# Source of the squared K and Q projections used for the norm bounds in the context projection and the query projection

A Trainium2 kernel in raw Bass, reviewed for correctness before it was run.

## The reference

~~~python
import numpy as np
import jax
import jax.numpy as jnp
def _softmax(x, axis=-1):
    return jax.nn.softmax(x, axis=axis)
def _gelu(x):
    return jax.nn.gelu(x, approximate=True)
def _silu(x):
    return jax.nn.silu(x)
def _sigmoid(x):
    return jax.nn.sigmoid(x)
def _layernorm(x, axis=-1, eps=1e-05):
    m = jnp.mean(x, axis=axis, keepdims=True)
    v = jnp.var(x, axis=axis, keepdims=True)
    return (x - m) / jnp.sqrt(v + eps)
def _scatter_add(tgt, idx, src, axis=0):
    return tgt.at[idx].add(src)
def _segment_sum(src, seg, n):
    return jax.ops.segment_sum(src, seg, n)
kernel_name = 'mk_decoder_preln_d1_seqx_r2_4a93a6'
def setup_inputs(seed: int=0):
    np.random.seed(seed)
    _w = jnp.asarray
    def _rec_inputs():
        import jax
        import jax.numpy as jnp
        _rk = jax.random.key(seed)
        x = 7.22e-05 + 1 * jax.random.normal(jax.random.fold_in(_rk, 1), (2, 1024, 512), jnp.float32)
        _lenS = 1024 - jax.random.randint(jax.random.fold_in(_rk, 7), (2,), 0, max(1, 1024 // 4) + 1, jnp.int32)
        _lenS2 = 2048 - jax.random.randint(jax.random.fold_in(_rk, 8), (2,), 0, max(1, 2048 // 4) + 1, jnp.int32)
        _ctx_1024P = jax.random.normal(jax.random.fold_in(_rk, 11), (2, 16, 512), jnp.float32)
        _ctx_1024c = jax.random.dirichlet(jax.random.fold_in(_rk, 511), 0.3 * jnp.ones((16,), jnp.float32), (2, 2048))
        _ctx_1024t = jnp.einsum('bsk,bkd->bsd', _ctx_1024c, _ctx_1024P)
        _ctx_1024t = _ctx_1024t * jax.lax.rsqrt(jnp.mean(jnp.square(_ctx_1024t)) + 1e-12) * 0.953939
        ctx_1024 = 4.13588e-05 + 0.999923 * (_ctx_1024t + 0.3 * jax.random.normal(jax.random.fold_in(_rk, 611), (2, 2048, 512), jnp.float32))
        _validS = jnp.arange(1024)[None, :] < _lenS[:, None]
        _validS2 = jnp.arange(2048)[None, :] < _lenS2[:, None]
        _causal = jnp.tril(jnp.ones((1024, 1024), dtype=bool))
        mask_BxSxS2_if1 = jnp.where(jnp.ones((2, 1024, 2048), dtype=bool), 1, 0).astype(jnp.int32)
        return (x, ctx_1024, mask_BxSxS2_if1)
    x, ctx_1024, mask_BxSxS2_if1 = _rec_inputs()
    def _L0_attn_setup():
        import jax, jax.numpy as jnp
        import numpy as np
        B, N, DIM = (2, 1024, 512)
        H, DH = (16, 64)
        EPS = 1e-12
        def _l2norm(t):
            n = jnp.sqrt(jnp.sum(t * t, axis=-1, keepdims=True))
            return t / jnp.maximum(n, EPS)
        key = jax.random.key(seed)
        ks = jax.random.split(key, 8)
        inner = H * DH
        s = 0.02
        return {'x': jax.random.normal(ks[0], (B, N, DIM), dtype=jnp.float32), 'Wq': jax.random.normal(ks[1], (inner, DIM), dtype=jnp.float32) * s, 'Wk': jax.random.normal(ks[2], (inner, DIM), dtype=jnp.float32) * s, 'Wv': jax.random.normal(ks[3], (inner, DIM), dtype=jnp.float32) * s, 'Wo': jax.random.normal(ks[4], (DIM, inner), dtype=jnp.float32) * s, 'bo': jnp.zeros((DIM,), dtype=jnp.float32), 'q_scale': jnp.ones((H, 1, DH), dtype=jnp.float32), 'k_scale': jnp.ones((H, 1, DH), dtype=jnp.float32)}
    _L0_attn_all = _L0_attn_setup()
    _L0_attn_in = {k: v for k, v in _L0_attn_all.items() if k in ('Wq', 'Wk', 'Wv', 'Wo', 'bo', 'q_scale', 'k_scale')}
    del _L0_attn_all
    def _L0_xattn_setup():
        import jax, jax.numpy as jnp
        import numpy as np
        N_HEAD = 16
        D_MODEL = 512
        D_K = D_MODEL // N_HEAD
        NEG = -1000000000.0
        key = jax.random.key(seed)
        ks = jax.random.split(key, 7)
        B, L = (4, 1024)
        q = jax.random.normal(ks[0], (B, L, D_MODEL), dtype=jnp.float32)
        k = jax.random.normal(ks[1], (B, L, D_MODEL), dtype=jnp.float32)
        v = jax.random.normal(ks[2], (B, L, D_MODEL), dtype=jnp.float32)
        mask = jnp.ones((B, L, L), dtype=jnp.int32)
        s = 1.0 / np.sqrt(D_MODEL)
        w_q = jax.random.normal(ks[3], (D_MODEL, D_MODEL), dtype=jnp.float32) * s
        w_k = jax.random.normal(ks[4], (D_MODEL, D_MODEL), dtype=jnp.float32) * s
        w_v = jax.random.normal(ks[5], (D_MODEL, D_MODEL), dtype=jnp.float32) * s
        w_o = jax.random.normal(ks[6], (D_MODEL, D_MODEL), dtype=jnp.float32) * s
        return {'q': q, 'k': k, 'v': v, 'w_q': w_q, 'w_k': w_k, 'w_v': w_v, 'w_o': w_o, 'mask': mask}
    _L0_xattn_all = _L0_xattn_setup()
    _L0_xattn_in = {k: v for k, v in _L0_xattn_all.items() if k in ('w_q', 'w_k', 'w_v', 'w_o')}
    del _L0_xattn_all
    def _L0_ffn_setup():
        import jax, jax.numpy as jnp
        import numpy as np
        D_MODEL = 512
        M = 64
        INNER = 16
        key = jax.random.key(seed)
        ks = jax.random.split(key, 9)
        def init(k, shape, fan_in):
            bound = 1.0 / np.sqrt(fan_in)
            return jax.random.uniform(k, shape, jnp.float32, -bound, bound)
        x = jax.random.normal(ks[0], (16, 2048, D_MODEL), dtype=jnp.float32)
        Win = init(ks[1], (D_MODEL, M), D_MODEL)
        bin_ = init(ks[2], (M,), D_MODEL)
        W1 = init(ks[3], (M, INNER), 1)
        b1 = init(ks[4], (M, INNER), 1)
        W2 = init(ks[5], (M, INNER), INNER)
        b2 = init(ks[6], (M,), INNER)
        Wout = init(ks[7], (M, D_MODEL), M)
        bout = init(ks[8], (D_MODEL,), M)
        return {'x': x, 'Win': Win, 'bin_': bin_, 'W1': W1, 'b1': b1, 'W2': W2, 'b2': b2, 'Wout': Wout, 'bout': bout}
    _L0_ffn_all = _L0_ffn_setup()
    _L0_ffn_in = {k: v for k, v in _L0_ffn_all.items() if k in ('Win', 'bin_', 'W1', 'b1', 'W2', 'b2', 'Wout', 'bout')}
    del _L0_ffn_all
    return {'x': x, 'ctx_1024': ctx_1024, 'mask_BxSxS2_if1': mask_BxSxS2_if1, 'L0_attn_Wq': _L0_attn_in['Wq'], 'L0_attn_Wk': _L0_attn_in['Wk'], 'L0_attn_Wv': _L0_attn_in['Wv'], 'L0_attn_Wo': _L0_attn_in['Wo'], 'L0_attn_bo': _L0_attn_in['bo'], 'L0_attn_q_scale': _L0_attn_in['q_scale'], 'L0_attn_k_scale': _L0_attn_in['k_scale'], 'L0_xattn_w_q': _L0_xattn_in['w_q'], 'L0_xattn_w_k': _L0_xattn_in['w_k'], 'L0_xattn_w_v': _L0_xattn_in['w_v'], 'L0_xattn_w_o': _L0_xattn_in['w_o'], 'L0_ffn_Win': _L0_ffn_in['Win'], 'L0_ffn_bin_': _L0_ffn_in['bin_'], 'L0_ffn_W1': _L0_ffn_in['W1'], 'L0_ffn_b1': _L0_ffn_in['b1'], 'L0_ffn_W2': _L0_ffn_in['W2'], 'L0_ffn_b2': _L0_ffn_in['b2'], 'L0_ffn_Wout': _L0_ffn_in['Wout'], 'L0_ffn_bout': _L0_ffn_in['bout']}
def reference(x, ctx_1024, mask_BxSxS2_if1, L0_attn_Wq, L0_attn_Wk, L0_attn_Wv, L0_attn_Wo, L0_attn_bo, L0_attn_q_scale, L0_attn_k_scale, L0_xattn_w_q, L0_xattn_w_k, L0_xattn_w_v, L0_xattn_w_o, L0_ffn_Win, L0_ffn_bin_, L0_ffn_W1, L0_ffn_b1, L0_ffn_W2, L0_ffn_b2, L0_ffn_Wout, L0_ffn_bout):
    import jax
    import jax.numpy as jnp
    def _L0_attn_ref(x, Wq, Wk, Wv, Wo, bo, q_scale, k_scale):
        import jax, jax.numpy as jnp
        import numpy as np
        B, N, DIM = (2, 1024, 512)
        H, DH = (16, 64)
        EPS = 1e-12
        def _l2norm(t):
            n = jnp.sqrt(jnp.sum(t * t, axis=-1, keepdims=True))
            return t / jnp.maximum(n, EPS)
        b, n, _ = x.shape
        q = jnp.einsum('bnd,ed->bne', x, Wq).reshape(b, n, H, DH).transpose(0, 2, 1, 3)
        k = jnp.einsum('bnd,ed->bne', x, Wk).reshape(b, n, H, DH).transpose(0, 2, 1, 3)
        v = jnp.einsum('bnd,ed->bne', x, Wv).reshape(b, n, H, DH).transpose(0, 2, 1, 3)
        q = _l2norm(q) * q_scale
        k = _l2norm(k) * k_scale
        attn = jnp.einsum('bhid,bhjd->bhij', q, k) * DH ** (-0.5)
        attn = jax.nn.softmax(attn, axis=-1)
        out = jnp.einsum('bhij,bhjd->bhid', attn, v)
        out = out.transpose(0, 2, 1, 3).reshape(b, n, H * DH)
        return jnp.einsum('bne,de->bnd', out, Wo) + bo
    def _L0_xattn_ref(q, k, v, w_q, w_k, w_v, w_o, mask):
        import jax, jax.numpy as jnp
        import numpy as np
        N_HEAD = 16
        D_MODEL = 512
        D_K = D_MODEL // N_HEAD
        NEG = -1000000000.0
        B, Lq, _ = q.shape
        temperature = jnp.asarray(D_K, q.dtype) ** 0.5
        qh = (q @ w_q.T).reshape(B, Lq, N_HEAD, D_K).transpose(0, 2, 1, 3)
        kh = (k @ w_k.T).reshape(B, -1, N_HEAD, D_K).transpose(0, 2, 1, 3)
        vh = (v @ w_v.T).reshape(B, -1, N_HEAD, D_K).transpose(0, 2, 1, 3)
        attn = jnp.einsum('bhqd,bhkd->bhqk', qh / temperature, kh)
        attn = jnp.where(mask[:, None, :, :] == 0, NEG, attn)
        attn = jax.nn.softmax(attn, axis=-1)
        out = jnp.einsum('bhqk,bhkd->bhqd', attn, vh)
        out = out.transpose(0, 2, 1, 3).reshape(B, Lq, D_MODEL)
        return out @ w_o.T
    def _L0_ffn_ref(x, Win, bin_, W1, b1, W2, b2, Wout, bout):
        import jax, jax.numpy as jnp
        import numpy as np
        D_MODEL = 512
        M = 64
        INNER = 16
        s = jnp.einsum('btd,dm->btm', x, Win) + bin_
        h = jax.nn.relu(s[..., None] * W1 + b1)
        g = jnp.einsum('btmh,mh->btm', h, W2) + b2
        out = jnp.einsum('btm,md->btd', g, Wout) + bout
        return out
    x = x + _L0_attn_ref(_layernorm(x, axis=-1), L0_attn_Wq, L0_attn_Wk, L0_attn_Wv, L0_attn_Wo, L0_attn_bo, L0_attn_q_scale, L0_attn_k_scale)
    x = x + _L0_xattn_ref(_layernorm(x, axis=-1), ctx_1024, ctx_1024, L0_xattn_w_q, L0_xattn_w_k, L0_xattn_w_v, L0_xattn_w_o, mask_BxSxS2_if1)
    x = x + _L0_ffn_ref(_layernorm(x, axis=-1), L0_ffn_Win, L0_ffn_bin_, L0_ffn_W1, L0_ffn_b1, L0_ffn_W2, L0_ffn_b2, L0_ffn_Wout, L0_ffn_bout)
    return x
_drawn_inputs = setup_inputs
def setup_inputs(seed=0):
    import zlib
    import numpy as np
    out = dict(_drawn_inputs(seed))
    spreads = {'L0_attn_bo': (0.0, 0.1), 'L0_attn_q_scale': (1.0, 0.6), 'L0_attn_k_scale': (1.0, 0.6)}
    factors = {'L0_attn_Wq': 8.0,
     'L0_attn_Wk': 8.0,
     'L0_attn_Wv': 7.577,
     'L0_attn_Wo': 7.51,
     'L0_ffn_bin_': 24.319}
    for name, (base, spread) in spreads.items():
        noise = np.random.default_rng([zlib.crc32(name.encode()), seed]).standard_normal(out[name].shape)
        drawn = base * np.exp(spread * noise) if base else spread * noise
        out[name] = jnp.asarray(drawn.astype(out[name].dtype))
    for name, factor in factors.items():
        out[name] = (out[name] * factor).astype(out[name].dtype)
    return out
~~~

## The kernel before

This version failed with a data race:

~~~text
PsumBankConflict: PSUM bank conflict (core 0): Activation READ(c_ps0) and the earlier DVE READ(c_ps0) both use PSUM bank 0, partitions 0-31, and nothing orders them: the earlier instruction is DVE instruction #756 and engine Activation is only synchronized with DVE instructions through #754. Two engines may not access one 2048-byte PSUM bank within the same 32-partition quadrant at the same time, reads included and whether or not their bytes overlap (here partitions 0-127 on DVE and 0-127 on Activation): the bank is one single-ported RAM per partition and the hardware does not arbitrate. On trn2 the NEFF runs to completion and NRT reports TRAINIUM_NC_ERROR_TYPE_PSUM_COLLISION (NRT_EXEC_COMPLETED_WITH_ERR, code 1004), a colliding read can return corrupted data and a colliding Activation or DVE write is mostly dropped; measured for every pairing of a PE write, an Activation read or write and a DVE read or write in one block, clean across quadrants and across banks. Order the two with a semaphore wait, or put them on different banks. (neuron-cc's scheduler fences such pairs, in a pass concourse does not run; Tile serializes the accesses to each PSUM bank.)
Prior Instruction I-6767 : DVE TensorTensor wait:S[c_khi]>=R[DVE_tmp_6764] out=[dt.float32r@c_klo_set:[[2048, 128], [1, 512]]] in=[dt.float32@c_ps0_set:[[512, 128], [1, 512]], dt.float32@c_khi_set:[[2048, 128], [1, 512]]] op=AluOpType.subtract  update:S[c_klo]++1
[cut]
~~~

Parts that the change does not touch are left out, as marked.

~~~python
from contextlib import ExitStack
import concourse.bass as bass
from concourse import mybir
P = 128
B, N, D = 2, 1024, 512
L = 2048
H, DH = 16, 64
DK = 32
INNER = H * DH
T = B * N
M, HID = 64, 16
LN_EPS = 1e-5
NORM_EPS = 1e-12
CONSTS = 5 + 4
SAFE = 60.0
DC = D // P
EC = INNER // P
PAIRS = H // 2
GROUPS = H // 4
TT = N // P
JT = L // P
HALF = 512
NH = N // HALF
ALU = mybir.AluOpType
ACT = mybir.ActivationFunctionType
F32 = mybir.dt.float32
F32R = mybir.dt.float32r
AX_X = mybir.AxisListType.X
def words(ap):
    return ap.bitcast(F32)
def decoder_layer(nc, x, ctxT, mask, wqkv, woT, bo, qk_scale, xwqT, xwkvT, xwoT,
                  win, bin_, w1, b1, w2, b2, wout, bout, out):
    top = ExitStack()
    with top:
        def sem(name):
            return top.enter_context(nc.semaphore(name))
        def scratch(name, shape, dt=F32):
            return nc.dram_tensor(name, shape, dt, kind="Internal").ap()
# ... lines 39 to 48 left out
        ident = top.enter_context(nc.sbuf_tensor("ident", [P, P], F32))
        ones = top.enter_context(nc.sbuf_tensor("ones", [P, 32], F32))
        ones_block = top.enter_context(nc.sbuf_tensor("ones_block", [P, P], F32R))
        norm2_k = top.enter_context(nc.sbuf_tensor("norm2_k", [P, B, L // HALF, GROUPS], F32))
        norm2_q = top.enter_context(nc.sbuf_tensor("norm2_q", [P, B, NH, GROUPS], F32))
        mask_min = top.enter_context(nc.sbuf_tensor("mask_min", [P, B * L // HALF], F32))
        flags = top.enter_context(nc.sbuf_tensor("flags", [P, 2], mybir.dt.int32))
# ... lines 56 to 58 left out
        def self_sem(name):
            self_sems.append(nc.alloc_semaphore(name=name))
# ... lines 61 to 84 left out
def self_attention(nc, sem, x, wqkv, qk_scale, attnT_dram, sum1_dram, ident, ones, ones_block, s_const,
                   scratch, flags, flag):
    with ExitStack() as outer:
        def sbo(name, shape, dt=F32):
            return outer.enter_context(nc.sbuf_tensor(name, shape, dt))
        xnT_hi = sbo("xnT_hi", [P, DC, T], F32R)
        xnT_lo = sbo("xnT_lo", [P, DC, T], F32R)
        with ExitStack() as ctx:
            tiles = T // P
            xt = ctx.enter_context(nc.sbuf_tensor("ln_x", [P, tiles, D], F32))
            xn = ctx.enter_context(nc.sbuf_tensor("ln_xn", [P, 2, D], F32))
            stats = ctx.enter_context(nc.sbuf_tensor("ln_stats", [P, tiles, 6], F32))
            mv = ctx.enter_context(nc.sbuf_tensor("ln_mv", [P, tiles, 2], F32))
            var = ctx.enter_context(nc.sbuf_tensor("ln_var", [P, tiles], F32))
            rstd = ctx.enter_context(nc.sbuf_tensor("ln_rstd", [P, tiles], F32))
            mhalf = ctx.enter_context(nc.sbuf_tensor("ln_mhalf", [P, tiles], F32))
            blocks = ctx.enter_context(nc.sbuf_tensor("ln_blocks", [P, P], F32))
            both_scales = ctx.enter_context(nc.sbuf_tensor("ln_scales", [P, PAIRS, 2], F32))
            prod = ctx.enter_context(nc.sbuf_tensor("ln_prod", [P, PAIRS], F32))
            prod2 = ctx.enter_context(nc.sbuf_tensor("ln_prod2", [P, PAIRS], F32))
            peak = ctx.enter_context(nc.sbuf_tensor("ln_peak", [P, 2], F32))
            tp = ctx.enter_context(nc.psum_tensor("ln_tp", [P, 2, HALF], F32))
# ... lines 107 to 193 left out
        with ExitStack() as inner:
            def sb(name, shape, dt=F32):
                return inner.enter_context(nc.sbuf_tensor(name, shape, dt))
# ... lines 197 to 216 left out
            sc_ps = [inner.enter_context(nc.psum_tensor(f"sc_ps{h}", [P, N], F32)) for h in range(2)]
            o_ps = inner.enter_context(nc.psum_tensor("o_ps", [P, N], F32))
            m_ps = [inner.enter_context(nc.psum_tensor(f"m_ps{i}", [P, HALF], F32)) for i in range(2)]
# ... lines 220 to 244 left out
            def _(sp):
# ... lines 246 to 248 left out
                def duplicate(v, par, k):
# ... lines 250 to 252 left out
                    for st in (kh_st, kl_st):
                        sp.dma_start(words(st[par][0][64:128, cols]), words(st[par][0][0:64, cols])).then_inc(s_dup, 16)
                        sp.dma_start(words(st[par][1][0:64, cols]), words(st[par][1][64:128, cols])).then_inc(s_dup, 16)
                def store(u, p, b):
                    sp.wait_ge(s_osb, u + 1)
# ... lines 258 to 413 left out
            def _(act):
# ... lines 415 to 418 left out
                def keep(v, par, t, first=False):
                    act.wait_ge(s_proj, 8 * v + t + 1)
                    k = t // 2
                    if not (first and k < 2):
                        act.wait_ge(s_ss, 4 * v + k - 1)
                    act.activation(sq[:, k % 2, t % 2, :], m_ps[t % 2][:, 0:2 * P], ACT.Square)
                    act.activation(qkv[par][:, t, :], m_ps[t % 2][:, 0:W3], ACT.Copy).then_inc(s_qkv, 1)
                def high(v, par, p, k):
# ... lines 427 to 592 left out
def exact_inputs(nc, sem, xnT_hi, xnT_lo, wqkv, qk_scale, gq_dram, gk_dram, gv_dram, ident, flag):
    with ExitStack() as ctx:
        def sb(name, shape, dt=F32):
            return ctx.enter_context(nc.sbuf_tensor("gi_" + name, shape, dt))
# ... lines 597 to 607 left out
        m_ps = ctx.enter_context(nc.psum_tensor("gi_m", [P, HALF], F32))
        t_ps = ctx.enter_context(nc.psum_tensor("gi_t", [P, HALF], F32))
# ... lines 610 to 630 left out
        def _(act):
            taken = act.value_load(flag, min_val=0, max_val=1)
            with act.If(taken > 0):
                with act.Fori(0, PAIRS) as p:
                    act.wait_ge(s_w, 32 * p + 32)
                    act.activation(w_hi[:], w_raw[:], ACT.Copy).then_inc(s_whi, 1)
                    for b in range(B):
                        with act.Fori(0, TT) as t:
                            s = B * TT * p + TT * b + t
                            act.wait_ge(s_st, 48 * s + 48)
                            act.activation(x_hi[:], words(xnT_hi[:, :, bass.ds(t * P + b * N, P)]), ACT.Copy)
                            act.activation(x_lo[:], words(xnT_lo[:, :, bass.ds(t * P + b * N, P)]), ACT.Copy)\
                                .then_inc(s_cur, 1)
                            act.wait_ge(s_mm, s + 1)
                            act.activation(qkv[:], m_ps[:, 0:W3], ACT.Copy)
                            act.activation(sq[:], m_ps[:, 0:2 * P], ACT.Square).then_inc(s_qkv, 1)
                            act.wait_ge(s_tr, s + 1)
                            for i in range(2):
# ... lines 649 to 697 left out
def exact_attention(nc, sem, tag, flag, G, HG, K, W, KT, scale, load_q, load_k, load_v, mask, store_o, store_sums, ones):
    with ExitStack() as ctx:
        def sb(name, shape, dt=F32):
            return ctx.enter_context(nc.sbuf_tensor(tag + name, shape, dt))
# ... lines 702 to 717 left out
        sc_ps = ctx.enter_context(nc.psum_tensor(tag + "sc_ps", [P, HALF], F32))
        o_ps = ctx.enter_context(nc.psum_tensor(tag + "o_ps", [P, HALF], F32))
        den_ps = ctx.enter_context(nc.psum_tensor(tag + "den_ps", [P, HALF], F32))
# ... lines 721 to 726 left out
        NV = 1 if mask is None else 5
# ... lines 728 to 730 left out
        UNITS = B * G * HG * NH
# ... lines 732 to 845 left out
def cross_flag(nc, sem, norm2_q, norm2_k, mask_min, flags):
    with ExitStack() as ctx:
        def sb(name, shape):
            return ctx.enter_context(nc.sbuf_tensor("f_" + name, shape, F32))
# ... lines 850 to 877 left out
def context_projections(nc, sem, ctxT, mask, xwkvT, k2_dram, v2_dram, ones_block, norm2_k, mask_min):
    CH = L // HALF
    with ExitStack() as ctx:
        def sb(name, shape, dt=F32):
            return ctx.enter_context(nc.sbuf_tensor(name, shape, dt))
        w_raw = sb("c_wraw", [P, 2, DC, D])
        w_hi = sb("c_whi", [P, 2, DC, D], F32R)
        w_lo = sb("c_wlo", [P, 2, DC, D], F32R)
        c_raw = [sb(f"c_raw{i}", [P, DC, HALF]) for i in range(2)]
        c_hi = [sb(f"c_hi{i}", [P, DC, HALF], F32R) for i in range(2)]
        c_lo = [sb(f"c_lo{i}", [P, DC, HALF], F32R) for i in range(2)]
        k_hi = sb("c_khi", [P, GROUPS, HALF], F32R)
        k_lo = sb("c_klo", [P, GROUPS, HALF], F32R)
        v_sb = sb("c_v", [P, 4, D])
        k_sq = sb("c_ksq", [P, GROUPS, HALF], F32R)
        CHUNKS = B * CH
        mask_rows = mask.rearrange("b l t -> (b l t)").rearrange("(n p v) -> n p v", n=CHUNKS, p=P)
        mask_sb = [sb(f"c_mask{i}", [P, B * L * N // (CHUNKS * P)], mybir.dt.int32) for i in range(2)]
        ps = [ctx.enter_context(nc.psum_tensor(f"c_ps{i}", [P, HALF], F32)) for i in range(8)]
        s_w, s_whi, s_wlo = sem("c_w"), sem("c_whi"), sem("c_wlo")
        s_raw = [sem(f"c_raw{i}") for i in range(2)]
        s_hi, s_lo = sem("c_hi"), sem("c_lo")
        s_mm = sem("c_mm")
        s_khi, s_klo, s_v = sem("c_khi"), sem("c_klo"), sem("c_v")
        s_kst, s_vst = sem("c_kst"), sem("c_vst")
        s_ksq = sem("c_ksq")
        s_norm, s_top = sem("c_norm"), sem("c_top")
        s_mask = [sem(f"c_mask{i}") for i in range(2)]
        s_min = sem("c_min")
        block = ctx.enter_context(nc.Block())
        @block.sync
        def _(sp):
            sp.nop().then_inc(s_kst, 128)
            sp.nop().then_inc(s_vst, 64)
            for i in range(2):
                sp.dma_start(w_raw[:, i], xwkvT[i].rearrange("(c q) e -> q c e", q=P)).then_inc(s_w, 16)
            for b in range(B):
                sp.dma_start(c_raw[b][:], ctxT[b, 0].rearrange("(c q) t -> q c t", q=P)).then_inc(s_raw[b], 16)
            for b in range(B):
                sp.dma_start(mask_sb[b][:], mask_rows[b]).then_inc(s_mask[b], 16)
            with sp.Fori(0, CH) as jc:
                for b in range(B):
                    n = B * jc + b
                    sp.wait_ge(s_hi, n + 1)
                    sp.wait_ge(s_lo, n + 1)
                    sp.dma_start(c_raw[b][:], ctxT[b, (jc + 1) % CH].rearrange("(c q) t -> q c t", q=P))\
                        .then_inc(s_raw[b], 16)
                    sp.wait_ge(s_min, n + 1)
                    sp.dma_start(mask_sb[b][:], mask_rows[B * ((jc + 1) % CH) + b]).then_inc(s_mask[b], 16)
                    sp.wait_ge(s_klo, GROUPS * n + GROUPS)
                    for g in range(GROUPS):
                        for i, part in enumerate((k_hi, k_lo)):
                            sp.dma_start(k2_dram[GROUPS * b + g, :, i, :, bass.ds(jc * HALF, HALF)],
                                         words(part[:, g, :])).then_inc(s_kst, 16)
                    sp.wait_ge(s_v, 4 * n + 8)
                    for t in range(4):
                        sp.dma_start(v2_dram[GROUPS * b:GROUPS * (b + 1)].rearrange("g q t e -> t q g e")[4 * jc + t],
                                     v_sb[:, t, :].rearrange("p (g e) -> p g e", e=P)).then_inc(s_vst, 16)
            sp.wait_ge(s_kst, 128 + 128 * B * CH)
            sp.wait_ge(s_vst, 64 + 64 * B * CH)
            for b in range(B):
                sp.wait_ge(s_raw[b], 16 * (CH + 1))
                sp.wait_ge(s_mask[b], 16 * (CH + 1))
        @block.scalar
        def _(act):
            act.nop().then_inc(s_v, 4)
            act.nop().then_inc(s_top, GROUPS)
            act.nop().then_inc(s_norm, GROUPS)
            act.wait_ge(s_w, 32)
            act.activation(w_hi[:], w_raw[:], ACT.Copy).then_inc(s_whi, 1)
            act.wait_ge(s_raw[0], 16)
            act.activation(c_hi[0][:], c_raw[0][:], ACT.Copy).then_inc(s_hi, 1)
            with act.Fori(0, CH) as jc:
                for b in range(B):
                    n = B * jc + b
                    act.wait_ge(s_raw[1 - b], 16 * jc + 16 + 16 * b)
                    act.wait_ge(s_mm, 8 * n + 16)
                    act.activation(c_hi[1 - b][:], c_raw[1 - b][:], ACT.Copy).then_inc(s_hi, 1)
                    act.wait_ge(s_kst, 128 * n + 128)
                    for g in range(GROUPS):
                        act.wait_ge(s_mm, 8 * n + g + 17)
                        act.activation(k_hi[:, g, :], ps[g][:], ACT.Copy).then_inc(s_khi, 1)
                    act.wait_ge(s_norm, GROUPS * n + GROUPS)
                    for g in range(GROUPS):
                        act.activation(k_sq[:, g, :], ps[g][:], ACT.Square).then_inc(s_ksq, 1)
                    act.wait_ge(s_vst, 64 * n + 64)
                    for t in range(4):
                        act.wait_ge(s_mm, 8 * n + 4 + t + 17)
                        act.activation(v_sb[:, t, :], ps[4 + t][:], ACT.Copy).then_inc(s_v, 1)
        @block.vector
        def _(dve):
            dve.wait_ge(s_whi, 1)
            dve.tensor_tensor(w_lo[:], w_raw[:], w_hi[:].bitcast(F32), ALU.subtract).then_inc(s_wlo, 1)
            dve.wait_ge(s_hi, 1)
            dve.tensor_tensor(c_lo[0][:], c_raw[0][:], c_hi[0][:].bitcast(F32), ALU.subtract).then_inc(s_lo, 1)
            with dve.Fori(0, CH) as jc:
                for b in range(B):
                    n = B * jc + b
                    dve.wait_ge(s_hi, n + 2)
                    dve.tensor_tensor(c_lo[1 - b][:], c_raw[1 - b][:], c_hi[1 - b][:].bitcast(F32),
                                      ALU.subtract).then_inc(s_lo, 1)
                    dve.wait_ge(s_kst, 128 * n + 128)
                    for g in range(GROUPS):
                        dve.wait_ge(s_khi, GROUPS * n + g + 1)
                        dve.tensor_tensor(k_lo[:, g, :], ps[g][:], k_hi[:, g, :].bitcast(F32),
                                          ALU.subtract).then_inc(s_klo, 1)
                    dve.wait_ge(s_mask[b], 16 * jc + 16)
                    dve.tensor_reduce(mask_min[:, bass.ds(n, 1)], mask_sb[b][:].bitcast(mybir.dt.uint32), AX_X,
                                      ALU.min).then_inc(s_min, 1)
                    for g in range(GROUPS):
                        dve.wait_ge(s_norm, GROUPS * n + g + 1 + GROUPS)
                        dve.tensor_reduce(norm2_k[:, b, bass.ds(jc, 1), g], ps[g][:], AX_X, ALU.max).then_inc(s_top, 1)
        @block.tensor
        def _(pe):
            pe.nop().then_inc(s_mm, 16)
            pe.wait_ge(s_whi, 1)
            pe.wait_ge(s_wlo, 1)
            with pe.Fori(0, CH) as jc:
                for b in range(B):
                    n = B * jc + b
                    pe.wait_ge(s_hi, n + 1)
                    pe.wait_ge(s_lo, n + 1)
                    for g in range(GROUPS):
                        pe.wait_ge(s_top, GROUPS * n + g + 1)
                        e = slice(g * P, (g + 1) * P)
                        for c in range(DC):
                            pe.matmul(ps[g][:], w_hi[:, 0, c, e], c_hi[b][:, c, :], start=(c == 0), stop=False)
                            pe.matmul(ps[g][:], w_hi[:, 0, c, e], c_lo[b][:, c, :], start=False, stop=False)
                            last = pe.matmul(ps[g][:], w_lo[:, 0, c, e], c_hi[b][:, c, :], start=False, stop=(c == DC - 1))
                        last.then_inc(s_mm, 1)
                    for t in range(4):
                        pe.wait_ge(s_v, 4 * n + t + 1)
                        tok = slice(t * P, (t + 1) * P)
                        for c in range(DC):
                            pe.matmul(ps[4 + t][:], c_hi[b][:, c, tok], w_hi[:, 1, c, :], start=(c == 0), stop=False)
                            pe.matmul(ps[4 + t][:], c_hi[b][:, c, tok], w_lo[:, 1, c, :], start=False, stop=False)
                            last = pe.matmul(ps[4 + t][:], c_lo[b][:, c, tok], w_hi[:, 1, c, :], start=False,
                                             stop=(c == DC - 1))
                        last.then_inc(s_mm, 1)
                        if t == 1:
                            pe.wait_ge(s_klo, GROUPS * n + GROUPS)
                            for g in range(GROUPS):
                                pe.wait_ge(s_ksq, GROUPS * n + g + 1)
                                pe.matmul(ps[g][:], ones_block[:], k_sq[:, g, :], start=True, stop=True).then_inc(s_norm, 1)
def cross_attention(nc, sem, q2_dram, k2_dram, v2_dram, attn2T_dram, sum2_dram, ones):
    with ExitStack() as ctx:
        def sb(name, shape, dt=F32):
            return ctx.enter_context(nc.sbuf_tensor(name, shape, dt))
        k_st = [[sb(f"d_k{i}{h}", [P, L], F32R) for h in range(4)] for i in range(2)]
        q_st = [[sb(f"d_q{i}{h}", [P, N], F32R) for h in range(4)] for i in range(2)]
        v_sb = [sb(f"d_v{i}", [P, JT, P]) for i in range(2)]
        probs = [sb(f"d_p{i}", [P, 4 * HALF]) for i in range(2)]
        acc = [sb(f"d_acc{f}", [P, 4 * HALF]) for f in range(NH)]
        o_sb = [sb(f"d_o{f}", [P, HALF]) for f in range(NH)]
        den_sb = [sb(f"d_den{f}", [P, HALF]) for f in range(NH)]
        sc_ps = [ctx.enter_context(nc.psum_tensor(f"d_sc{i}", [P, 2 * HALF], F32)) for i in range(2)]
        o_ps = [ctx.enter_context(nc.psum_tensor(f"d_ops{f}", [P, HALF], F32)) for f in range(NH)]
        den_ps = [ctx.enter_context(nc.psum_tensor(f"d_dps{f}", [P, HALF], F32)) for f in range(NH)]
        s_in = [sem(f"d_in{i}") for i in range(2)]
        s_sc, s_pr, s_pv = sem("d_sc"), sem("d_pr"), sem("d_pv")
        s_acc, s_den = sem("d_acc"), sem("d_den")
        s_osb, s_dsb = sem("d_osb"), sem("d_dsb")
        s_ost, s_dst = ([sem(f"d_{k}{f}") for f in range(NH)] for k in ("ost", "dst"))
        block = ctx.enter_context(nc.Block())
        ITS, STEPS = B * GROUPS, NH * JT
        LOADS = 16 * (4 * 3 + 1)
        on_pe = [j for j in range(JT) if j % 4 == 3]
        on_dve = [j for j in range(1, JT) if j not in on_pe]
        ADDS = 2 * len(on_dve)
# ... lines 1047 to 1049 left out
        def _(sp):
# ... lines 1051 to 1053 left out
            def load(it, par):
                for h in range(4):
                    for i in range(2):
                        sp.dma_start(words(k_st[par][h][64 * i:64 * i + 64, :]),
                                     k2_dram[it, h, i].unsqueeze(0).to_broadcast([2, DK, L])).then_inc(s_in[par], 16)
                    sp.dma_start(words(q_st[par][h][:]), q2_dram[it, h].rearrange("s q t -> (s q) t").unsqueeze(0)
                                 .to_broadcast([2, 2 * DK, N])).then_inc(s_in[par], 16)
                sp.dma_start(v_sb[par][:], v2_dram[it]).then_inc(s_in[par], 16)
# ... lines 1062 to 1198 left out
def output_projection(nc, sem, tag, attn_dram, sum_dram, rsum_dram, w_dram, bias, res_dram, keep_dram, ident,
                      query=None, ffn=None):
    C, HP = sum_dram.shape[1], sum_dram.shape[2]
    W = P // HP
    CH = N // HALF
    TC = HALF // P
    VALS = B * H * N // P
    with ExitStack() as ctx:
        def sb(name, shape, dt=F32):
            return ctx.enter_context(nc.sbuf_tensor(tag + name, shape, dt))
# ... lines 1209 to 1227 left out
        o_ps = [ctx.enter_context(nc.psum_tensor(f"{tag}o_ps{i}", [P, HALF], F32)) for i in range(TC)]
        t_ps = [ctx.enter_context(nc.psum_tensor(f"{tag}t_ps{i}", [P, HALF], F32)) for i in range(2)]
        z_ps = [ctx.enter_context(nc.psum_tensor(f"{tag}z_ps{i}", [P, HALF], F32)) for i in range(2)]
        if bias is not None:
            bias_bc = sb("bias", [P, D])
        NW = C // DC
        if query is not None:
            xwqT, q2_dram, ones_block, norm2_q = query
            wq_hi = sb("wqhi", [P, DC, D], F32R)
            wq_lo = sb("wqlo", [P, DC, D], F32R)
            q_hi = sb("qhi", [P, GROUPS, HALF], F32R)
            q_lo = sb("qlo", [P, GROUPS, HALF], F32R)
            q_sq = sb("qsq", [P, GROUPS, HALF], F32R)
        else:
            win, bin_, w1, b1, w2, b2, wout, bout, out = ffn
            HH = HID // 2
# ... lines 1244 to 1266 left out
        s_xn, s_tr, s_thi, s_tlo = s("xn"), s("tr"), s("thi"), s("tlo")
        s_qsq, s_norm, s_top = s("qsq"), s("norm"), s("top")
        s_z, s_qhi, s_qlo, s_qst = s("z"), s("qhi"), s("qlo"), s("qst")
        s_s, s_relu, s_g, s_f, s_fb, s_fin, s_fst = s("s"), s("relu"), s("g"), s("f"), s("fb"), s("fin"), [s("fst0"), s("fst1")]
        block = ctx.enter_context(nc.Block())
        @block.sync
        def _(sp):
# ... lines 1274 to 1315 left out
            for b in range(B):
                for half in range(CH):
# ... lines 1318 to 1327 left out
                    if query is not None:
                        sp.wait_ge(s_qlo, GROUPS * n + 2 + GROUPS)
                        for i, part in enumerate((q_hi, q_lo)):
                            for g in range(GROUPS):
                                sp.dma_start(q2_dram.rearrange("(b g) h s q t -> b g h s q t", g=GROUPS)
                                             [b, g, :, i, :, half * HALF:(half + 1) * HALF], words(part[:, g, :]))\
                                    .then_inc(s_qst, 8 * 2)
                    else:
# ... lines 1336 to 1360 left out
        def _(dve):
# ... lines 1362 to 1376 left out
            with dve.Fori(0, B) as b:
                for half in range(CH):
# ... lines 1379 to 1389 left out
                    for t in range(TC):
                        dve.wait_ge(s_mm, TC * n + t + 1)
                        if bias is not None:
                            dve.tensor_tensor(y[:, t, :], o_ps[t][:], bias_bc[:], ALU.add).then_inc(s_y0, 1)
                            dve.wait_ge(s_y0, TC * n + t + 1)
                            dve.tensor_tensor(y[:, t, :], y[:, t, :], res[:, t, :], ALU.add).then_inc(s_y, 1)
                        else:
                            dve.tensor_tensor(y[:, t, :], o_ps[t][:], res[:, t, :], ALU.add).then_inc(s_y, 1)
                        dve.wait_ge(s_y, TC * n + t + 1)
                        dve.bn_stats(stats[:, t, :], y[:, t, :]).then_inc(s_st, 1)
                        dve.wait_ge(s_den, 16)
                        dve.wait_ge(s_st, TC * n + t + 1)
                        dve.bn_aggr(mv[:, t, :], stats[:, t, :]).then_inc(s_ag, 1)
                    dve.wait_ge(s_ag, TC * n + TC)
                    dve.tensor_scalar(var[:], mv[:, :, 1], LN_EPS, None, ALU.add).then_inc(s_var, 1)
                    dve.wait_ge(s_rstd, n + 1)
                    for t in range(TC + 1):
                        if t < TC:
                            if t >= 2:
                                dve.wait_ge(s_tr, TC * n + t - 1)
                            dve.tensor_scalar(xn[:, t % 2, :], y[:, t, :], mv[:, t, 0:1], rstd[:, t:t + 1],
                                              ALU.subtract, ALU.mult).then_inc(s_xn, 1)
                        if t >= 1:
                            dve.wait_ge(s_thi, TC * n + t)
                            cols = slice((t - 1) * P, t * P)
                            dve.tensor_tensor(xT_lo[:, :, cols], t_ps[(t - 1) % 2][:].rearrange("p (c t) -> p c t", c=DC),
                                              xT_hi[:, :, cols].bitcast(F32), ALU.subtract).then_inc(s_tlo, 1)
                    if query is not None:
                        for g in range(GROUPS):
                            dve.wait_ge(s_qhi, GROUPS * n + g + 1)
                            dve.tensor_tensor(q_lo[:, g, :], z_ps[g % 2][:], q_hi[:, g, :].bitcast(F32),
                                              ALU.subtract).then_inc(s_qlo, 1)
                        for g in range(GROUPS):
                            dve.wait_ge(s_norm, GROUPS * n + g + 1)
                            dve.tensor_reduce(norm2_q[:, bass.ds(b, 1), half, g], t_ps[g % 2][:], AX_X, ALU.max)\
                                .then_inc(s_top, 1)
                    else:
                        dve.wait_ge(s_small, 16 * 14)
                        dve.wait_ge(s_z, n + 1)
                        dve.tensor_scalar(s_sb[:], z_ps[0][:], bin_sb[:, 0:1], None, ALU.add).then_inc(s_s, 1)
                        dve.wait_ge(s_f, TC * n + 1)
                        for j in range(HH):
                            dve.wait_ge(s_relu, HH * n + j + 1)
                            if j == 0:
                                dve.tensor_scalar(g_sb[:], relu[:, 0, :], small[:, 2 * HH:2 * HH + 1], b2_sb[:, 0:1],
                                                  ALU.mult, ALU.add).then_inc(s_g, 1)
                            else:
                                dve.wait_ge(s_g, HH * n + j + 1)
                                dve.scalar_tensor_tensor(out=g_sb[:], in0=relu[:, j % 2, :],
                                                         scalar=small[:, 2 * HH + j:2 * HH + j + 1], in1=g_sb[:],
                                                         op0=ALU.mult, op1=ALU.add).then_inc(s_g, 1)
                        for t in range(TC):
                            dve.wait_ge(s_f, TC * n + t + 2)
                            dve.wait_ge(s_fst[t % 2], 8 * TC * n + 16 * (t // 2 + 1))
                            dve.tensor_tensor(fin[:, t % 2, :], z_ps[t % 2][:], bout_bc[:], ALU.add).then_inc(s_fb, 1)
                            dve.wait_ge(s_fb, TC * n + t + 1)
                            dve.tensor_tensor(fin[:, t % 2, :], fin[:, t % 2, :], y[:, t, :], ALU.add).then_inc(s_fin, 1)
        @block.scalar
        def _(act):
            for i in range(NW):
                act.wait_ge(s_w, 16 * (i + 1))
                act.activation(w_hi[:, i * DC:(i + 1) * DC], w_raw[:], ACT.Copy).then_inc(s_whi, 1)
            if query is not None:
                act.wait_ge(s_w, 16 * (NW + 1))
                act.activation(wq_hi[:], w_raw[:], ACT.Copy).then_inc(s_whi, 1)
            else:
                act.wait_ge(s_small, 16 * 14)
                act.activation(wi_hi[:], wi_raw[:], ACT.Copy).then_inc(s_whi, 1)
            with act.Fori(0, B) as b:
                for half in range(CH):
                    n = CH * b + half
                    act.wait_ge(s_div, n + 1)
                    act.activation(o_hi[:], o_raw[half][:], ACT.Copy).then_inc(s_hi, 1)
                    for t in range(TC):
                        act.wait_ge(s_tr, TC * n + t + 1)
                        act.activation(xT_hi[:, :, t * P:(t + 1) * P],
                                       t_ps[t % 2][:].rearrange("p (c t) -> p c t", c=DC), ACT.Copy).then_inc(s_thi, 1)
                    if query is not None:
                        act.wait_ge(s_qst, 128 * n + 64)
                        for g in range(GROUPS):
                            act.wait_ge(s_z, GROUPS * n + g + 1)
                            act.activation(q_hi[:, g, :], z_ps[g % 2][:], ACT.Copy).then_inc(s_qhi, 1)
                            act.activation(q_sq[:, g, :], z_ps[g % 2][:], ACT.Square).then_inc(s_qsq, 1)
                    else:
                        act.wait_ge(s_s, n + 1)
                        for j in range(HH):
                            act.wait_ge(s_g, HH * n + j)
                            act.activation(relu[:, j % 2, :], s_sb[:], ACT.Relu, bias=small[:, HH + j:HH + j + 1],
                                           scale=small[:, j:j + 1]).then_inc(s_relu, 1)
        @block.tensor
        def _(pe):
            pe.nop().then_inc(s_f, 1)
            pe.nop().then_inc(s_qsq, GROUPS)
            pe.nop().then_inc(s_top, 2)
            def norm(n, g):
                pe.wait_ge(s_qsq, GROUPS * n + g + 1 + GROUPS)
                pe.wait_ge(s_top, GROUPS * n + g + 1)
                pe.matmul(t_ps[g % 2][:], ones_block[:], q_sq[:, g, :], start=True, stop=True).then_inc(s_norm, 1)
            pe.wait_ge(s_whi, NW + 1)
            pe.wait_ge(s_wlo, NW + 1)
            with pe.Fori(0, B) as b:
                for half in range(CH):
                    n = CH * b + half
                    pe.wait_ge(s_hi, n + 1)
                    pe.wait_ge(s_lo, n + 2)
                    for t in range(TC):
                        tok = slice(t * P, (t + 1) * P)
                        for c in range(C):
                            pe.matmul(o_ps[t][:], o_hi[:, c, tok], w_hi[:, c, :], start=(c == 0), stop=False)
                            pe.matmul(o_ps[t][:], o_hi[:, c, tok], w_lo[:, c, :], start=False, stop=False)
                            last = pe.matmul(o_ps[t][:], o_lo[:, c, tok], w_hi[:, c, :], start=False, stop=(c == C - 1))
                        last.then_inc(s_mm, 1)
                    for t in range(TC):
                        pe.wait_ge(s_xn, TC * n + t + 1)
                        pe.wait_ge(s_tlo, TC * n + t + 1)
                        for c in range(DC):
                            last = pe.transpose(t_ps[t % 2][:, c * P:(c + 1) * P], xn[:, t % 2, c * P:(c + 1) * P], ident[:])
                        last.then_inc(s_tr, 1)
                    pe.wait_ge(s_tlo, TC * n + TC + 2)
                    if query is not None:
                        for g in range(GROUPS):
                            pe.wait_ge(s_qlo, GROUPS * n + g + 1)
                            pe.wait_ge(s_qsq, GROUPS * n + g - 1 + GROUPS)
                            e = slice(g * P, (g + 1) * P)
                            for c in range(DC):
                                pe.matmul(z_ps[g % 2][:], wq_hi[:, c, e], xT_hi[:, c, :], start=(c == 0), stop=False)
                                pe.matmul(z_ps[g % 2][:], wq_hi[:, c, e], xT_lo[:, c, :], start=False, stop=False)
                                last = pe.matmul(z_ps[g % 2][:], wq_lo[:, c, e], xT_hi[:, c, :], start=False,
                                                 stop=(c == DC - 1))
                            last.then_inc(s_z, 1)
                            if g >= 1:
                                norm(n, g - 1)
                        norm(n, GROUPS - 1)
                    else:
                        for c in range(DC):
                            pe.matmul(z_ps[0][:], wi_hi[:, c, :], xT_hi[:, c, :], start=(c == 0), stop=False)
                            pe.matmul(z_ps[0][:], wi_hi[:, c, :], xT_lo[:, c, :], start=False, stop=False)
                            last = pe.matmul(z_ps[0][:], wi_lo[:, c, :], xT_hi[:, c, :], start=False, stop=(c == DC - 1))
                        last.then_inc(s_z, 1)
                        pe.wait_ge(s_g, HH * n + HH + 1)
                        for t in range(TC):
                            if t >= 2:
                                pe.wait_ge(s_fb, TC * n + t - 1)
                            pe.matmul(z_ps[t % 2][:], g_sb[:, t * P:(t + 1) * P], wo2[:], start=True, stop=True)\
                                .then_inc(s_f, 1)
def kernel(**inputs):
    import numpy as np
    import concourse.bacc as bacc
    from concourse.bass_utils import run_bass_kernel_spmd
    a = {k: np.asarray(v) for k, v in inputs.items()}
    def t(name):
        return a[name].T
    wqkv = np.stack([t("L0_attn_Wq").reshape(D, PAIRS, P), t("L0_attn_Wk").reshape(D, PAIRS, P),
                     t("L0_attn_Wv").reshape(D, PAIRS, P)], axis=2)
    arrays = {
        "x": a["x"],
        "ctxT": a["ctx_1024"].reshape(B, L // HALF, HALF, D).transpose(0, 1, 3, 2),
        "mask": a["mask_BxSxS2_if1"].transpose(0, 2, 1),
        "wqkv": wqkv.transpose(1, 0, 2, 3).reshape(PAIRS, D, 3 * P),
        "woT": t("L0_attn_Wo"),
        "bo": a["L0_attn_bo"],
        "qk_scale": np.stack([a["L0_attn_q_scale"].reshape(PAIRS, P), a["L0_attn_k_scale"].reshape(PAIRS, P)], axis=2),
        "xwqT": t("L0_xattn_w_q"),
        "xwkvT": np.stack([t("L0_xattn_w_k"), t("L0_xattn_w_v")]),
        "xwoT": t("L0_xattn_w_o"),
# ... lines 1555 to 1559 left out
    for name, value in arrays.items():
        arrays[name] = np.ascontiguousarray(value)
        args[name] = nc.dram_tensor(name, value.shape, mybir.dt.from_np(value.dtype), kind="ExternalInput").ap()
    args["out"] = nc.dram_tensor("out", (B, N, D), F32, kind="ExternalOutput").ap()
# ... lines 1564 to 1566 left out
~~~

## The change

The kernel bounds the cross-attention scores by squaring the projected K and Q, summing each head's squares with a ones-block matmul, and taking the maximum over tokens. ScalarE now squares the rounded high part, `k_hi` or `q_hi`, which is already in SBUF, where it used to read the PSUM accumulator a second time. VectorE therefore has that accumulator bank to itself while it forms the low part by subtraction. A wait on ScalarE's own copy semaphore orders each square after the copy that produces its input.

~~~diff
--- before.py
+++ after.py
@@ -958,9 +958,10 @@
                         act.wait_ge(s_mm, 8 * n + g + 17)
                         act.activation(k_hi[:, g, :], ps[g][:], ACT.Copy).then_inc(s_khi, 1)
                     act.wait_ge(s_norm, GROUPS * n + GROUPS)
                     for g in range(GROUPS):
-                        act.activation(k_sq[:, g, :], ps[g][:], ACT.Square).then_inc(s_ksq, 1)
+                        act.wait_ge(s_khi, GROUPS * n + g + 1)
+                        act.activation(k_sq[:, g, :], words(k_hi[:, g, :]), ACT.Square).then_inc(s_ksq, 1)
                     act.wait_ge(s_vst, 64 * n + 64)
                     for t in range(4):
                         act.wait_ge(s_mm, 8 * n + 4 + t + 17)
                         act.activation(v_sb[:, t, :], ps[4 + t][:], ACT.Copy).then_inc(s_v, 1)
@@ -1468,9 +1469,10 @@
                         act.wait_ge(s_qst, 128 * n + 64)
                         for g in range(GROUPS):
                             act.wait_ge(s_z, GROUPS * n + g + 1)
                             act.activation(q_hi[:, g, :], z_ps[g % 2][:], ACT.Copy).then_inc(s_qhi, 1)
-                            act.activation(q_sq[:, g, :], z_ps[g % 2][:], ACT.Square).then_inc(s_qsq, 1)
+                            act.wait_ge(s_qhi, GROUPS * n + g + 1)
+                            act.activation(q_sq[:, g, :], words(q_hi[:, g, :]), ACT.Square).then_inc(s_qsq, 1)
                     else:
                         act.wait_ge(s_s, n + 1)
                         for j in range(HH):
                             act.wait_ge(s_g, HH * n + j)
~~~

## The check

The check is the build for the chip, then a run in the instruction-level simulator with its race detector on. The run must end, and the outputs must be finite and agree with the reference within bounds. The ways it can end:

A. it passes
B. a data race: two accesses to the same memory (SBUF, PSUM or DRAM) that nothing orders, a PSUM bank conflict among them
C. a semaphore race: a wait that different increments can meet, or an increment or clear that is not ordered with a wait and can change what the wait sees
D. deadlock or hang: instructions wait on each other for ever, whether the build finds the cycle, the simulator stops, or the run times out
E. NaN or inf turns up in an output or on the way
F. wrong values: finite, but they differ from the reference by more than the check allows
G. a read of memory that was never written or still holds another tile's data, or an access out of bounds
H. the build refuses the kernel: no space, an operand or instruction that the hardware rules do not allow, or a check of the builder such as low-precision accumulation
I. the chip stops the program with an error

## The review, before the run

**The reported conflict.** In `context_projections`, the ScalarE copy of `ps[g]` precedes `s_khi`. VectorE reads `ps[g]` only after `dve.wait_ge(s_khi, GROUPS * n + g + 1)`. ScalarE then leaves that bank alone until the next trip. ScalarE copying `ps[g+1]` beside VectorE reading `ps[g]` is safe, because each `[P, HALF]` fp32 tensor fills one 2 KiB bank. `z_ps[g % 2]` in the query branch gets the same cure.

**New read of `k_hi` / `q_hi`.**
- RAW on one engine: `act.wait_ge(s_khi, GROUPS * n + g + 1)` matches the increment of copy (n, g). Only ScalarE increments it, with no priming. `s_qhi` has the same form, and VectorE's identical wait agrees with a start at zero.
- WAR on K: the next trip's copy waits for `s_mm >= 8 * n + g + 17`. PE posts that after its norm matmuls waited for all four `s_ksq` of the previous trip.
- WAR on Q: `s_z` of the next trip follows `norm(n, GROUPS - 1)`, which waited for the last `s_qsq`.
- Stores: 8 DMAs × 16 = 128 per trip, matching `128 * n + 128` on `s_kst`. `128 * n + 64` on `s_qst` implies a priming of 64 in omitted lines.

**PE writing the norms.**
- K: `ps[g]` is overwritten after `s_klo >= 4n + 4` and `s_ksq >= 4n + g + 1`. VectorE's low-part reads are finished, and ScalarE's copies come before those.
- VectorE reduces `ps[g]` after `s_norm >= 4n + g + 5`, which is 4 primed plus this trip's g + 1. PE reuses the bank after `s_top >= 4n + g + 1` with 4 primed, so the earlier reduction is over.
- Q: `z_ps[g % 2]` waits for `s_qlo >= 4n + g + 1`. With the 2 primed that SP's wait implies, this is the subtraction of g − 2.
- `t_ps[g % 2]` is written after every `s_tlo` of the trip and `s_top >= 4n + g + 1` with 2 primed, which is the reduction of g − 2. The next trip's transposes wait for `s_xn`, which VectorE posts after its reductions.

**Deadlock.** The added waits name copies earlier in the same ScalarE stream. In the query branch, `norm(n, 2)` needs the reduction of g = 0, which sits behind `q_lo` of g = 3. PE posts `s_z` for g = 3 before `norm(n, 2)`, so the chain closes. In the K branch, PE's wait after `t == 1` needs no V copy of the current trip. ScalarE can therefore finish its squares first.

**Semaphore races.** Primed `s_norm`, `s_top` and `s_qsq` have increments from two engines. The non-priming increments depend on waits that the priming has already met, so no wait has two possible explanations.

**Build.** `words()` is a module-level F32 bitcast, already used on `part[:, g, :]`. The squares still go to F32R tiles, as their matmuls want. No memory is added. The extra register wait values follow forms already in use.

**Numerics.** `k_hi` squared differs from the full square by only the rounding of the high part. It feeds `norm2_k` and `norm2_q`, which appear to choose only between the fast and exact paths. Weights of scale 1/sqrt(512) and layer-normed input put the score bound near 20, far below `SAFE = 60.0`. The rounding should not flip the branch.

**Other PSUM pairs.** V banks `ps[4 + t]` have only PE and ScalarE, ordered by `s_mm` and `s_v`. `t_ps` reads go ScalarE then VectorE through `s_thi`. In the FFN, `z_ps` is read by VectorE alone, and `s_g`, `s_f` and `s_fb` fit with 1 primed for `s_g` and `s_f`.

**Least trust.** The earlier run stopped at the first K group of `context_projections`: #754 fits `c_lo[0]` and #756 the first `k_lo`. The query branch, `cross_flag`, `cross_attention` and the FFN were not reached then, and much of them is omitted. A second bank conflict in `cross_attention` is the main remaining doubt.

Chances: A 75%, B 12%, C 2%, D 3%, E 1%, F 4%, G 1%, H 1%, I 1%.

Forecast: A.

## The result

The version passed the check.

## Why

The earlier run decides what had to change. It reported `Activation READ(c_ps0) and the earlier DVE READ(c_ps0)`, and its prior instruction is the subtraction that writes `c_klo` from `c_ps0` and `c_khi`. ScalarE's old square read `ps[g]` behind `act.wait_ge(s_norm, GROUPS * n + GROUPS)`. `s_norm` is primed with 4, so at n = 0 that wait is met at once, and later it only confirms the previous trip's norm matmuls. Nothing ordered the square against VectorE's read of the same bank.

**K banks.** The square now reads `words(k_hi[:, g, :])`. ScalarE's only read of `ps[g]` in a trip is the copy that posts `s_khi`, and VectorE subtracts after `dve.wait_ge(s_khi, GROUPS * n + g + 1)`. PE overwrites the bank with norms after `pe.wait_ge(s_klo, GROUPS * n + GROUPS)`, so both readers are done. PE starts the next projection in that bank after `pe.wait_ge(s_top, GROUPS * n + g + 1)`; with 4 primed, VectorE's reduction of the previous trip is over.

**Q banks.** The query branch had the same shape on `z_ps[g % 2]` and got the same change. Had it kept its PSUM source, the square would have followed its copy directly while `s_qhi` released VectorE onto the same bank. That is the pattern the detector named in the K block (not run).

**The new read.** Copy (n, g) is the (4n + g + 1)-th increment of `s_khi`, which is exactly the added wait; `s_qhi` counts alike. In the K branch four copies precede the squares. In the Q branch the square comes right after its own copy, so the wait is the only thing between write and read. A value one higher would hang ScalarE: at g = 3 in K, and at the first g in Q, it would wait for a copy later in its own stream. One lower would leave each square's own copy unordered with it. Neither was run.

**Reuse of buffers.** The next trip's copy into `k_hi` waits for `act.wait_ge(s_kst, 128 * n + 128)`: 8 stores of 16, with 128 primed. It also waits for `s_mm >= 8 * n + g + 17`, which PE posts after the previous trip's norm matmuls. `k_sq` is covered by that chain and by the kept `s_norm` wait. `q_sq` is covered because the next trip's `s_z` comes after `norm(n, GROUPS - 1)` on PE.

**Numbers.** `k_hi` and `q_hi` are the rounded high parts of the same sums, so their squares differ from the old ones only by that rounding. The outputs were within bounds.

**Not settled.** The pass does not show which path the flag chose, nor how far the norm bound lay from `SAFE = 60.0`. No run leaves out one of the two added waits or one of the two changed squares, so the share of each is read from the code. Primings such as the 64 on `s_qst` lie in lines left out. That `cross_attention` and the other blocks are free of detected races rests on the pass alone, and the pass covers only the path that ran.

## On a chip

Nothing shown ran on a chip. The PSUM page of the Trainium skill says that two engines in one bank and quadrant collide even on reads, and the code now orders each such pair examined here by semaphore. Whether the simulator's float32r rounding of `k_hi` and `q_hi` equals the chip's is not covered by anything shown.

## The review in hindsight

The forecast was right. The deciding step was to ask, for each of the two sets of banks, which engine still reads it after the copy: "ScalarE then leaves that bank alone until the next trip." That closes the reported conflict by removing an access, and the review carried the same test to `z_ps[g % 2]`, which the failed run had not named.

It then checked what the new source brings in: the read after write on ScalarE through `s_khi`, the later overwrite of `k_hi` and `q_hi`, and the chance that the new waits close a cycle. Its chain through `norm(n, 2)` and the fourth `q_lo` is correct.

One place is thin. The reuse of `k_sq` and `q_sq` is not listed, although the kept `s_norm` wait and the `s_mm` chain both guard the first and the `s_z` chain guards the second. The remaining doubt over `cross_attention` was fair, since the failed run names only the context projection and much of the later code is left out.

## What to carry to other kernels

When a PSUM conflict is cured by giving one reader another source, list every remaining reader and writer of the bank, and look for the same pattern in sibling blocks that the failed run never named. Then treat the new source as a fresh dependency: count its semaphore against the wait, also when writer and reader share an engine, and follow the buffer to its next overwrite. A wait that priming has already met orders none of the first trip's work.
